# A change to a kernel

A Trainium2 kernel in Tile for eight cores. Each change is traced through the code before it is run; then its result is given, and at the end why.

## The inputs

From the reference program:

~~~python
kernel_name = 'mk_xattn_ffn_d1_seqx_r4_d55149'
~~~

The reference program's inputs, by name, type and shape, before any split over the cores:

~~~text
x: bfloat16 [16, 128, 512]
ctx_1024: bfloat16 [16, 128, 256]
fside_BxSx2_0: bfloat16 [16, 128, 2]
L0_xattn_Wq: bfloat16 [512, 512]
L0_xattn_Wkv: bfloat16 [256, 1024]
L0_xattn_Wout: bfloat16 [512, 512]
L0_xattn_bout: bfloat16 [512]
L0_ffn_gate_w: bfloat16 [16, 512]
L0_ffn_bias: bfloat16 [16]
L0_ffn_shared_w1: bfloat16 [352, 512]
L0_ffn_shared_w3: bfloat16 [352, 512]
L0_ffn_shared_w2: bfloat16 [512, 352]
L0_ffn_w1: bfloat16 [16, 352, 512]
L0_ffn_w3: bfloat16 [16, 352, 512]
L0_ffn_w2: bfloat16 [16, 512, 352]
~~~

## The kernel

This version passes the check below. Parts that the changes do not touch are left out, as marked.

~~~python
import math
import numpy as np
from concourse import bass, mybir
BF = mybir.dt.bfloat16
F32 = mybir.dt.float32
I32 = mybir.dt.int32
U32 = mybir.dt.uint32
ALU = mybir.AluOpType
ACT = mybir.ActivationFunctionType
AX = mybir.AxisListType
E_ = mybir.EngineType
NCORE = 8
H = 512
I = 352
E = 16
# ... lines 16 to 21 stand in the diff
    return {
        "x": (ax, None, None),
        "ctx_1024": (ax, None, None),
# ... lines 25 to 31 stand in the diff
    freq[1, :, 0] = -f
    freq[1, :, 1] = f
    k[:, 0:16] = freq.reshape(-1)
    k[:, 16:24] = math.pi / 2
    p = np.arange(128)
    k[:, 33] = (p // 16) % 2
    k[:, 32] = 1 - k[:, 33]
    k[:, 34] = p
# ... lines 40 to 45 stand in the diff
    out = outs[0]
    groups = [list(range(NCORE))]
    NU = SLOTS + 1
    NP = SLOTS // 2
    with (
        tc.sbuf_pool(name="const", bufs=1) as cp,
        tc.sbuf_pool(name="work", bufs=2) as wp,
        tc.sbuf_pool(name="wts", bufs=1) as rp,
        tc.psum_pool(name="pbig", bufs=3) as pbig,
        tc.psum_pool(name="pav", bufs=3) as pav,
        tc.psum_pool(name="pt", bufs=2) as pt,
    ):
        bias_bc = cp.tile([128, E], BF, name="bias_bc")
        nc.sync.dma_start(out=bias_bc[:], in_=ins["L0_ffn_bias"][:].unsqueeze(0).broadcast_to([128, E]))
        pos = cp.tile([128, NB, 2], BF, name="pos")
# ... lines 61 to 67 stand in the diff
        nc.scalar.dma_start(out=c_sb[:], in_=ins["ctx_1024"].rearrange("b p f -> p b f"))
        wkv = cp.tile([128, 2, 1024], BF, name="wkv")
        nc.sync.dma_start(out=wkv[:], in_=ins["L0_xattn_Wkv"].rearrange("(t p) n -> p t n", p=128))
        wq = cp.tile([128, 4, H], BF, name="wq")
        nc.scalar.dma_start(out=wq[:], in_=ins["L0_xattn_Wq"].rearrange("(t p) n -> p t n", p=128))
        pid = nc.sync.partition_id()
        zz = cp.tile([128, 512], BF, name="zz")
        nc.vector.memset(zz[:], 0.0)
        ident = cp.tile([128, 128], BF, name="ident")
        nc.gpsimd.memset(ident[:], 0.0)
        nc.gpsimd.affine_select(
            out=ident[:], in_=ident[:], pattern=[[-1, 128]], compare_op=ALU.not_equal, fill=1.0, base=0, channel_multiplier=1
        )
        ones = cp.tile([1, 128], BF, name="ones")
        nc.gpsimd.memset(ones[:], 1.0)
        onec = cp.tile([128, 1], BF, name="onec")
        nc.gpsimd.memset(onec[:], 1.0)
        iot = cp.tile([128, E], F32, name="iot")
        nc.gpsimd.iota(iot[:], pattern=[[1, E]], base=0, channel_multiplier=0, allow_small_or_imprecise_dtypes=True)
        def warm(n):
            for _ in range(n):
                w = pbig.tile([128, 512], F32, tag="big", name="warm")
# ... lines 90 to 94 left out
        with tc.manual_schedule(engines={E_.PE, E_.DVE, E_.Activation, E_.Pool}):
            bias_f = cp.tile([128, E], F32, name="bias_f")
            nc.vector.tensor_copy(bias_f[:], bias_bc[:])
            sbias = cp.tile([128, E], F32, name="sbias")
            sidx = cp.tile([128, E], U32, name="sidx")
            bias_r = cp.tile([128, E], F32, name="bias_r")
            nc.vector.max(sbias[:, 0:8], bias_f[:])
            nc.vector.max_index(sidx[:, 0:8], sbias[:, 0:8], bias_f[:])
            pos_f = cp.tile([128, NB, 2], F32, name="pos_f")
            nc.vector.tensor_copy(pos_f[:], pos[:])
            srec = rp.tile([128, NCORE, I + 192], BF, name="srec")
            prec = [rp.tile([128, NCORE, 2 * I + 384], BF, name=f"prec{q}") for q in range(NP)]
            def w13_ap(u, j, kt, o, n):
                if u == 0:
                    return srec[:, j * 4 + kt, o : o + n]
                q, hf = divmod(u - 1, 2)
                return prec[q][:, hf * 4 + kt, j * I + o : j * I + o + n]
            def w2_ap(u, it, n, h0, hn):
                if u == 0:
                    return srec[0:n, h0 // 64 : (h0 + hn) // 64, I + it * 64 : I + (it + 1) * 64]
                q, hf = divmod(u - 1, 2)
                o = 2 * I + it * 128
                return prec[q][0:n, hf * 4 + h0 // 128 : hf * 4 + (h0 + hn) // 128, o : o + 128]
            kcol = nc.sync.snap((pid % 4) * 128)
            half = nc.sync.snap(pid // 4)
            sn13 = rp.tile([88, 2, 4, 128], BF, name="sn13")
            sn2 = rp.tile([64, I], BF, name="sn2")
            for j, n in enumerate(("L0_ffn_shared_w1", "L0_ffn_shared_w3")):
                nc.sync.dma_start(out=sn13[:, j], in_=ins[n][:, bass.ds(kcol, 128)].rearrange("(j p) h -> p j h", p=88))
            nc.sync.dma_start(out=sn2[:], in_=ins["L0_ffn_shared_w2"][bass.ds(pid * 64, 64), :])
            pn = []
            for q in range(NP):
                e = nc.values_load(
                    sidx[0:1, bass.ds(half + 2 * q, 1)],
                    engines=[mybir.EngineType.SP],
                    min_val=0,
                    max_val=E - 1,
                    skip_runtime_bounds_check_because="index of a value within 16 biases",
                )
                n13 = rp.tile([88, 2, 4, 128], BF, name=f"pn13_{q}")
                n2 = rp.tile([128, I], BF, name=f"pn2_{q}")
                for j, n in enumerate(("L0_ffn_w1", "L0_ffn_w3")):
                    nc.sync.dma_start(
                        out=n13[:, j],
                        in_=ins[n][bass.ds(e, 1), :, bass.ds(kcol, 128)].rearrange("a (j p) h -> p (a j) h", p=88),
                    )
                nc.sync.dma_start(out=n2[:], in_=ins["L0_ffn_w2"][bass.ds(e, 1), bass.ds(kcol, 128), :].rearrange("a h i -> (a h) i"))
                pn.append((n13, n2))
            wout = cp.tile([128, 4, H], BF, name="wout")
            nc.sync.dma_start(out=wout[:], in_=ins["L0_xattn_Wout"].rearrange("(t p) n -> p t n", p=128))
            ssend = rp.tile([128, I + 192], BF, name="ssend")
            psend = [rp.tile([128, 2 * I + 384], BF, name=f"psend{q}") for q in range(NP)]
            nc.gpsimd.memset(ssend[96:128, I + 128 : I + 192], 0.0)
            for t in psend:
                nc.gpsimd.memset(t[96:128, 2 * I + 256 : 2 * I + 384], 0.0)
            pidp = nc.tensor.partition_id()
            hoff = nc.tensor.snap((pidp // 4) * 512)
            ang = cp.tile([128, NB, 2, 2, 4, 2], F32, name="ang")
            for d in range(2):
                nc.vector.tensor_mul(
                    ang[:, :, :, d].rearrange("p b t f c -> p b t (f c)"),
                    kc[:, 0:16].rearrange("p (t f) -> p t f", t=2).unsqueeze(1).broadcast_to([128, NB, 2, 8]),
                    pos_f[:, :, d : d + 1].unsqueeze(3).broadcast_to([128, NB, 2, 8]),
# ... lines 158 to 163 left out
            ki = cp.tile([128, 64], I32, name="ki")
            nc.vector.tensor_scalar(kf[:], angf, 1.0 / (2 * math.pi), None, ALU.mult)
# ... lines 166 to 169 left out
            sidx_f = cp.tile([128, E], F32, name="sidx_f")
            nc.vector.tensor_copy(sidx_f[:], sidx[:])
            red = cp.tile([128, 64], F32, name="red")
            nc.vector.scalar_tensor_tensor(red[:], kf[:], -2 * math.pi, angf, ALU.mult, ALU.add)
            perm = cp.tile([E, E], BF, name="perm")
            nc.vector.tensor_scalar(perm[:], sidx_f[0:E, :], iopf[0:E, :], None, ALU.is_equal)
            nc.vector.tensor_scalar(red[:], red[:], math.pi, -math.pi, ALU.min, ALU.max)
            tab = cp.tile([128, NB, 2, 16], BF, name="tab")
            nc.scalar.activation(tab[:].rearrange("p b t f -> p (b t f)"), red[:], ACT.Sin)
            nc.scalar.preload_act_table_set("exp_and_others")
            gate = cp.tile([E, H], BF, name="gate")
            nc.scalar.dma_start(out=gate[:], in_=ins["L0_ffn_gate_w"][:, :])
            bout = cp.tile([1, H], BF, name="bout")
            nc.scalar.dma_start(out=bout[:], in_=ins["L0_xattn_bout"][:].unsqueeze(0))
            mva = [cp.tile([128, 2], F32, name=f"mva{b}") for b in range(NB)]
            rsa = [cp.tile([128, 1], F32, name=f"rsa{b}") for b in range(NB)]
            def ln1_stats(b):
                st = wp.tile([128, 6], F32, tag="lnst", name="st")
                nc.vector.bn_stats(st[:], x_sb[:, b])
# ... lines 189 to 195 stand in the diff
                nc.gpsimd.tensor_copy(selm[:], ident[0:E, 0:E].unsqueeze(2).broadcast_to([E, E, 128]))
            selm = cp.tile([E, E, 128], BF, name="selm")
# ... lines 198 to 211 stand in the diff
            flag = cp.tile([1, 1], I32, name="flag")
            def tslot():
                return pt.tile([128, 512], BF, tag="t", name="pt")[:]
            cps, xps = {}, {}
            def c_pe(b):
                cps[b] = tslot()[:, 0:256].rearrange("p (t c) -> p t c", t=2)
                for t in range(2):
                    nc.tensor.transpose(cps[b][:, t, :], c_sb[:, b, t * 128 : (t + 1) * 128], ident[:])
            def c_dve(b):
                nc.vector.tensor_copy(cT[b][:], cps[b])
            def proj_k(b, nf=0):
                pk = pav.tile([128, H], F32, tag="a", name=f"pk{b}")
                fil(pk[:], nf)
                for t in range(2):
                    nc.tensor.matmul(pk[:], cT[b][:, t, :], wkv[:, t, 0:512], start=(t == 0), stop=(t == 1))
                nc.scalar.copy(raw[f"k{b}"][:], pk[:])
            def xn_dve(b):
                xps[b] = wp.tile([128, H], BF, tag="xn", name=f"xn{b}")
                nc.vector.tensor_scalar(xps[b][:], x_sb[:, b], mva[b][:, 0:1], rsa[b][:], ALU.subtract, ALU.mult)
            def x_pe(b):
                xn = xps[b]
                xps[b] = tslot().rearrange("p (t c) -> p t c", t=4)
                for t in range(4):
                    nc.tensor.transpose(xps[b][:, t, :], xn[:, t * 128 : (t + 1) * 128], ident[:])
            def x_dve(b):
                nc.vector.tensor_copy(xT[b][:], xps[b])
            def proj_q(b, nf=0):
                pq = pav.tile([128, H], F32, tag="a", name=f"pq{b}")
# ... lines 240 to 242 left out
                nc.scalar.copy(raw[f"q{b}"][:], pq[:])
            def front_v(b):
                pv = pav.tile([128, H], F32, tag="a", name=f"pv{b}")
                for t in range(2):
                    nc.tensor.matmul(pv[:], cT[b][:, t, :], wkv[:, t, 512:1024], start=(t == 0), stop=(t == 1))
                nc.scalar.copy(vaug[b][:, :, 0:16], pv[:].rearrange("p (h d) -> p h d", d=16))
            rots, pTs = {}, {}
            def rope_dve(nm, b, mid=None):
                r = raw[nm]
                m1 = wp.tile([128, H], BF, tag="m1", name=f"m1{nm}")
                m2 = wp.tile([128, NH, 8, 2], BF, tag="m2", name=f"m2{nm}")
                nc.vector.tensor_mul(
                    m1[:].rearrange("p (a c) -> p a c", c=16),
                    r[:].rearrange("p (a c) -> p a c", c=16),
                    tab[:, b, 0].unsqueeze(1).broadcast_to([128, NH, 16]),
# ... lines 258 to 260 left out
                for c in range(2):
                    nc.vector.tensor_mul(m2[:, :, :, c], rw[:, :, :, 1 - c], ts[:, :, c].unsqueeze(1).broadcast_to([128, NH, 8]))
                if mid:
                    mid()
                rots[nm] = rot = wp.tile([128, H], BF, tag="rot", name=f"rot{nm}")
                nc.vector.tensor_add(rot[:], m1[:], m2[:].rearrange("p a b c -> p (a b c)"))
            def rope_pe(nm):
                pTs[nm] = pT = tslot().rearrange("p (t c) -> p t c", t=4)
                for c in range(4):
                    nc.tensor.transpose(pT[:, c, :], rots[nm][:, c * 128 : (c + 1) * 128], ident[:])
            def k_even(b):
                nc.scalar.mul(kE[b][:], pTs[f"k{b}"], mask_e)
            def k_odd_act(b):
                nc.scalar.mul(kO[b][:], pTs[f"k{b}"], mask_o)
            def k_even_dve(b):
                nc.vector.tensor_scalar(kE[b][:], pTs[f"k{b}"], mask_e, None, ALU.mult)
            def k_odd(b):
                nc.vector.tensor_scalar(kO[b][:], pTs[f"k{b}"], mask_o, None, ALU.mult)
            def q_done(b):
                nc.vector.tensor_copy(qT[b][:], pTs[f"q{b}"])
            def gates():
                pg = tslot().bitcast(F32)[:, 0:64].rearrange("p (t c) -> p t c", t=4)
                for c in range(4):
                    nc.tensor.matmul(pg[:, c, :], gate[:, c * 128 : (c + 1) * 128], perm[:], start=True, stop=True)
                nc.vector.tensor_copy(gT[:], pg)
            shp = {}
            def shared_pe():
                shp[0] = wbf = pt.tile([128, 544], BF, tag="t", name="p13s")
                p13 = wbf[:, 0:352].rearrange("p (a b) -> p a b", a=4)
                flat = sn13[:].rearrange("p a j h -> p (a j h)")
                for j in range(4):
                    nc.tensor.transpose(p13[:, j, :], flat[:, bass.ds(hoff + j * 128, 128)], ident[0:88, 0:88])
                p2 = wbf[:, 352:544].rearrange("p (a b) -> p a b", a=3)
                for j, (o, n) in enumerate(ITILES):
                    nc.tensor.transpose(p2[0:n, j, :], sn2[:, o : o + n], ident[0:64, 0:64])
            def shared_send(cc):
                wbf = shp[0]
                nc.scalar.copy(ssend[:, 0 : I + 128], wbf[:, 0 : I + 128])
                nc.scalar.copy(ssend[0:96, I + 128 : I + 192], wbf[0:96, I + 128 : I + 192])
                inc = cc.remote_dma_broadcast_einops(srec[:], ssend[:], remote_sem=cc.sems[0], repeat="R p f -> S p R f")
                cc.wait_inc(cc.sems[0], inc, acquire=[srec[:]])
            p2s, p13s = {}, {}
            def pair_pe(q):
                n13, n2 = pn[q]
                p13s[q] = pt.tile([128, 704], BF, tag="t", name="p13")
                p13 = p13s[q][:].rearrange("p (a b c) -> p a b c", a=2, b=4)
                for a in range(2):
                    for j in range(4):
                        nc.tensor.transpose(p13[:, a, j, :], n13[:, a, j, :], ident[0:88, 0:88])
                p2s[q] = p2 = tslot()[:, 0:384].rearrange("p (a b) -> p a b", a=3)
                for j, (o, n) in enumerate(ITILES):
                    nc.tensor.transpose(p2[0:n, j, :], n2[:, o : o + n], ident[:])
            def pair_send(cc, q, cp13, cp2):
                d, p2 = psend[q], p2s[q]
                cp13(d[:, 0 : 2 * I], p13s[q][:])
                cp2(d[:, 2 * I : 2 * I + 256], p2[:, 0:2, :].rearrange("p a b -> p (a b)"))
                cp2(d[0:96, 2 * I + 256 : 2 * I + 384], p2[0:96, 2, :])
# ... lines 318 to 323 stand in the diff
                fil(lgs[0][:].rearrange("p a b c -> p (a b c)"), nf)
                for c2 in range(2):
                    c = cpair * 2 + c2
                    for par, kk in ((0, kE[b]), (1, kO[b])):
                        for t in range(2):
                            g = j % 2 * 2 + t
                            nc.tensor.matmul(
                                lgs[t][:, c2, par, :],
                                kk[32 * g : 32 * g + 32, c, :],
                                qT[b][32 * g : 32 * g + 32, c, :],
                                start=True,
                                stop=True,
                                tile_position=(32 * g, 0),
                            )
                for t in range(2):
                    exs[2 * j + t] = wp.tile([128, 2, 2, 128], BF, tag="ex", name="ex", bufs=6)
                    nc.scalar.activation(exs[2 * j + t][:], lgs[t][:], ACT.Exp, scale=0.25)
            def vpair(j):
                values(2 * j)
                values(2 * j + 1)
            def values(i):
                b, cpair, g = i // 8, i // 4 % 2, i % 4
                if g == 0:
                    avs[i // 4] = pav.tile([128, 16, 17], F32, tag="a", name=f"av{i // 4}")
                av = avs[i // 4]
                for c2 in range(2):
                    for par in range(2):
                        hl = c2 * 8 + g * 2 + par
                        nc.tensor.matmul(
                            av[:, hl, :], exs[i][:, c2, par, :], vaug[b][:, cpair * 16 + hl, :], start=True, stop=True
                        )
            def norm(b, cpair):
                av = avs[b * 2 + cpair]
                rec = recs[:, b * 2 + cpair, :]
                nc.vector.reciprocal(rec, av[:, :, 16])
                nc.vector.tensor_mul(
                    attn[b][:, cpair * 256 : (cpair + 1) * 256].rearrange("p (h d) -> p h d", d=16),
                    av[:, :, 0:16],
# ... lines 362 to 382 stand in the diff
                nc.vector.bn_stats(st[:], po[:])
# ... lines 384 to 407 stand in the diff
                rt = wp.tile([128, E], F32, tag="rt", name="rt")
                nc.vector.scalar_tensor_tensor(rt[:], sc[:], 0.5, sbias[:], ALU.mult, ALU.add)
                m8 = wp.tile([128, 8], F32, tag="m8", name="m8")
                i8 = wp.tile([128, 8], U32, tag="i8", name="i8")
                f8 = wp.tile([128, 2], F32, tag="f8", name="f8")
                nc.vector.max(m8[:], rt[:])
                nc.vector.max_index(i8[:], m8[:], rt[:])
                nc.vector.tensor_copy(f8[:], i8[:, 0:2])
                mk = wp.tile([128, E], F32, tag="mk", name="mk")
                nc.vector.tensor_scalar(mk[:], iot[:], f8[:, 0:1], None, ALU.is_equal)
                nc.vector.scalar_tensor_tensor(mk[:], iot[:], f8[:, 1:2], mk[:], ALU.is_equal, ALU.add)
                sel = wp.tile([128, E], F32, tag="sel", name="sel")
# ... lines 420 to 426 stand in the diff
                bad = wp.tile([128, 1], F32, tag="bad", name="bad")
                nc.vector.tensor_scalar(cl[:], rf, 1e-20, 1e15, ALU.max, ALU.min)
                nc.vector.scalar_tensor_tensor(cl[:], cl[:], 1.0, rf, ALU.mult, ALU.not_equal, accum_out=bad[:])
                nc.vector.tensor_copy(cbt[:, 1, E : E + 1], bad[:])
            def count_flag():
                pc = tslot().bitcast(F32)[0:1, 0 : E + 1]
                for b in range(NB):
                    nc.tensor.matmul(pc, onec[:], cbt[:, b, :], start=(b == 0), stop=(b == NB - 1))
                cnt = wp.tile([1, E + 1], F32, tag="cnt", name="cnt")
                nc.vector.scalar_tensor_tensor(cnt[:], pc, 0.0, kc[0:1, 52 : 52 + E + 1], ALU.not_equal, ALU.mult)
# ... lines 437 to 444 stand in the diff
            turn = [0]
            def up(u, b0, nb, between=None, defer=False):
                late = []
                n_tok = nb * 128
                tok = slice(b0 * 128, b0 * 128 + n_tok)
                if u > 0:
                    pcw = pt.tile([128, 256], F32, tag="t", name="pcw")[:, 0:n_tok]
                    nc.tensor.matmul(pcw, selm[:, u - 1, :], combf[:, tok], start=True, stop=True)
                    cw = wp.tile([128, n_tok], BF, tag="cw", name="cw")
                    nc.scalar.copy(cw[:], pcw)
                for it, (o, n) in enumerate(ITILES):
                    if between and it in between:
                        between[it]()
                    turn[0] ^= 1
                    if turn[0]:
                        pab = pbig.tile([128, 2, n_tok], F32, tag="big", name="pab")
                    else:
                        pab = pav.tile([128, 2, n_tok], F32, tag="a", name="pab")
                    for j in range(2):
                        for kt in range(4):
                            nc.tensor.matmul(
                                pab[0:n, j, :], w13_ap(u, j, kt, o, n), hTf[:, kt, tok], start=(kt == 0), stop=(kt == 3)
                            )
                    s = wp.tile([128, n_tok], BF, tag="s", name="s", bufs=4)
                    nc.scalar.activation(s[0:n], pab[0:n, 0, :], ACT.Silu)
                    def mults(s=s, n=n, it=it, pab=pab):
                        if u > 0:
                            nc.vector.tensor_mul(s[0:n], s[0:n], cw[0:n])
                        nc.vector.tensor_mul(
                            hh[u][0:n, it, b0 : b0 + nb, :].rearrange("p b t -> p (b t)"), s[0:n], pab[0:n, 1, :]
                        )
                    late.append(mults)
                    if not defer:
# ... lines 478 to 520 stand in the diff
                    ln2(b)
                    hn_dve(b)
                    x1_out(b)
# ... lines 524 to 531 stand in the diff
                    engines=[E_.SP],
                    min_val=0,
# ... lines 534 to 594 stand in the diff
                    f()
            with tc.collective(
                replica_groups=groups, shared_outs=[srec[:]] + [t[:] for t in prec], sems=NP + 1
            ) as cc:
                ln1_stats(0)
                c_pe(0)
                c_dve(0)
                c_pe(1)
                ln1_stats(1)
                xn_dve(0)
                c_dve(1)
                pool_setup()
                proj_k(0, 2)
                x_pe(0)
                proj_k(1, 2)
                x_dve(0)
                rope_dve("k0", 0)
                proj_q(0, 2)
                shared_pe()
# ... lines 614 to 638 left out
                norm(0, 0)
# ... lines 640 to 647 left out
                norm(0, 1)
                lpair(5)
                vpair(4)
                out_half(0, 1)
                lpair(6)
                pair_pe(1)
                pair_send(cc, 1, dve, dve)
                ln2(0)
                vpair(5)
                norm(1, 0)
                hn_dve(0)
                lpair(7)
                out_pre(1)
                out_half(1, 0)
                vpair(6)
                h_out(0)
                route(0)
                nc.scalar.preload_act_table(ACT.Silu)
                x1_out(0)
                pair_pe(2)
# ... lines 668 to 695 stand in the diff
            every = [cp.tile([128, NCORE, HC], BF, name=f"every{i}") for i in range(2 * NB)]
            outv = out.rearrange("(r b) p (c f) -> b c p r f", r=NCORE, b=NB, c=2)
            with tc.collective(replica_groups=groups, shared_outs=[t[:] for t in every], sems=2 * NB) as cc:
                for b in range(NB):
                    for u in range(NU - 2, NU):
                        up(u, b, 1)
                    for c in range(2):
                        i = b * 2 + c
                        y = pav.tile([128, HC], F32, tag="a", name=f"y{i}")
                        for u in range(NU):
                            for it, (o, n) in enumerate(ITILES):
                                nc.tensor.matmul(
                                    y[:],
                                    hh[u][0:n, it, b, :],
                                    w2_ap(u, it, n, c * HC, HC),
                                    start=(u == 0 and it == 0),
                                    stop=(u == NU - 1 and it == 2),
                                )
                        nc.vector.tensor_add(osb[i][:], y[:], x1[b][:, c * HC : (c + 1) * HC])
                        inc = cc.remote_dma_broadcast_einops(every[i][:], osb[i][:], remote_sem=cc.sems[i], repeat="R p f -> S p R f")
                        cc.wait_inc(cc.sems[i], inc, acquire=[every[i][:]])
            for b in range(NB):
                for c in range(2):
                    nc.sync.dma_start(out=outv[b, c], in_=every[b * 2 + c][:])
~~~

## The check

Each version is built for the chip and then run in the instruction-level simulator with its race detector on. The run must end, and the outputs must be finite and agree with the reference within bounds. A version can fail by a data race, a semaphore race, a deadlock, NaN or inf, wrong values, a read of memory that it has not written, or a refusal by the build. The simulator fills memory that was never written with NaN and refuses most reads of bytes that still belong to an earlier tile. Tile gives a tile its slot at its first write; tiles of one tag take their slots in the order in which the code first writes them, while other ready work may be reordered; a deadlock over slots is found when the kernel is built. The race detector takes semaphore waits and drains, with what follows from them, as order. Queue order serves between TensorE's matmuls and transposes, except in the row-tile case below; on another engine it does not order a compute instruction's write after an earlier compute instruction's read, whatever the distance. It also counts as data races, when nothing orders them, two engines on one PSUM bank and 32-partition quadrant, reads included; two matmuls from different row tiles of one tiling mode into one bank and quadrant; and two Pool instructions in which different Q7 cores both read or both write the same 16 partitions, the cores being counted from each operand's start partition. A wait on an engine's compute instruction covers its earlier compute instructions. Most reads of SBUF or PSUM bytes last written under another tensor's name are refused, padding included.

## Change 1, to the kernel above

~~~diff
--- before.py
+++ after.py
@@ -16,6 +16,7 @@
 NB = 2
 NH = 32
 SLOTS = 6
+EARLY = (1, 2)
 ITILES = [(0, 128), (128, 128), (256, 96)]
 def input_shard_spec():
     ax = ("core_a", "core_b", "hbm")
@@ -25,7 +26,7 @@
         "fside_BxSx2_0": (ax, None, None),
     }
 def _consts():
-    k = np.zeros((128, 69), np.float32)
+    k = np.zeros((128, 73), np.float32)
     f = 10000.0 ** (-np.arange(4) / 4.0)
     freq = np.zeros((2, 4, 2), np.float32)
     freq[0] = f[:, None]
@@ -40,6 +41,7 @@
     k[:, 35:37] = -0.5
     k[:, 52:68] = np.arange(16) + 1
     k[:, 68] = 64
+    k[p, 69 + p // 32] = 1
     return k
 def kernel(tc, ins, outs):
     nc = tc.nc
@@ -61,7 +63,7 @@
         nc.scalar.dma_start(out=pos[:], in_=ins["fside_BxSx2_0"].rearrange("b p d -> p b d"))
         x_sb = cp.tile([128, NB, H], BF, name="x_sb")
         nc.sync.dma_start(out=x_sb[:], in_=ins["x"].rearrange("b p f -> p b f"))
-        kc = cp.tile([128, 69], F32, name="kc")
+        kc = cp.tile([128, 73], F32, name="kc")
         nc.gpsimd.dma_start(out=kc[:], in_=nc.inline_tensor(_consts(), name="kconsts")[:, :])
         mask_e, mask_o, iopf, mhalf = (kc[:, 32:33], kc[:, 33:34], kc[:, 34:35], kc[:, 35:37])
         c_sb = cp.tile([128, NB, 256], BF, name="c_sb")
@@ -189,7 +191,8 @@
                 nc.vector.bn_aggr(mva[b][:], st[:])
                 nc.vector.tensor_scalar(rsa[b][:], mva[b][:, 1:2], 1e-5, None, ALU.add)
                 nc.gpsimd.tensor_tensor(rsa[b][:], rsa[b][:], mhalf[:, 0:1], ALU.pow)
-            vaug = [cp.tile([128, NH, 17], BF, name=f"v{b}") for b in range(NB)]
+            vall = cp.tile([128, NB * NH, 17], BF, name="vall")
+            vaug = [vall[:, b * NH : (b + 1) * NH, :] for b in range(NB)]
             def pool_setup():
                 for b in range(NB):
                     nc.gpsimd.memset(vaug[b][:, :, 16], 1.0)
@@ -198,14 +201,19 @@
             cT = [cp.tile([128, 2, 128], BF, name=f"cT{b}") for b in range(NB)]
             xT = [cp.tile([128, 4, 128], BF, name=f"xT{b}") for b in range(NB)]
             raw = {n: cp.tile([128, H], BF, name=f"raw{n}") for n in ("k0", "q0", "k1", "q1")}
-            qT = [cp.tile([128, 4, 128], BF, name=f"qt{b}") for b in range(NB)]
-            kE = [cp.tile([128, 4, 128], BF, name=f"ke{b}") for b in range(NB)]
-            kO = [cp.tile([128, 4, 128], BF, name=f"ko{b}") for b in range(NB)]
+            qTall = cp.tile([128, NB * 4, 128], BF, name="qt")
+            qT = [qTall[:, b * 4 : b * 4 + 4, :] for b in range(NB)]
+            kEall = cp.tile([128, NB * 4, 128], BF, name="ke")
+            kE = [kEall[:, b * 4 : b * 4 + 4, :] for b in range(NB)]
+            kOall = cp.tile([128, NB * 4, 128], BF, name="ko")
+            kO = [kOall[:, b * 4 : b * 4 + 4, :] for b in range(NB)]
             gT = cp.tile([128, 4, E], BF, name="gT")
-            x1 = [cp.tile([128, H], F32, name=f"x1_{b}") for b in range(NB)]
+            x1all = cp.tile([128, NB, H], F32, name="x1")
+            x1 = [x1all[:, b, :] for b in range(NB)]
             hT = cp.tile([128, 4, NB, 128], BF, name="hT")
             combT = cp.tile([E, NB, 128], BF, name="combT")
-            attn = [cp.tile([128, H], BF, name=f"attn{b}") for b in range(NB)]
+            attnall = cp.tile([128, NB * 4, 128], BF, name="attn")
+            attn = [attnall[:, b * 4 : b * 4 + 4, :].rearrange("p c f -> p (c f)") for b in range(NB)]
             recs = cp.tile([128, 2 * NB, 16], F32, name="recs")
             cbt = cp.tile([128, NB, E + 1], BF, name="cbt")
             nc.gpsimd.memset(cbt[:, :, E], 0.0)
@@ -318,6 +326,16 @@
                 inc = cc.remote_dma_broadcast_einops(prec[q][:], d[:], remote_sem=cc.sems[q + 1], repeat="R p f -> S p R f")
                 cc.wait_inc(cc.sems[q + 1], inc, acquire=[prec[q][:]])
             exs, avs, pos_ = {}, {}, {}
+            def key(b):
+                return b if isinstance(b, int) else "x"
+            def at(t, b):
+                if isinstance(b, int):
+                    return t[:, b]
+                return t[:, bass.ds(b, 1)].rearrange("p a f -> p (a f)")
+            def hT_at(b):
+                if isinstance(b, int):
+                    return hT[:, :, b, :]
+                return hT[:, :, bass.ds(b, 1), :].rearrange("p c a f -> p c (a f)")
             def lpair(j, nf=1):
                 b, cpair = j // 4, j // 2 % 2
                 lgs = [pbig.tile([128, 2, 2, 128], F32, tag="big", name="lg") for _ in range(2)]
@@ -362,21 +380,21 @@
                     rec.unsqueeze(2).broadcast_to([128, 16, 16]),
                 )
             def out_pre(b):
-                po = pav.tile([128, H], F32, tag="a", name=f"po{b}")
+                po = pav.tile([128, H], F32, tag="a", name=f"po{key(b)}")
                 nc.tensor.matmul(po[:], ones[:], bout[:], start=True, stop=False)
-                nc.tensor.matmul(po[:], ident[:], x_sb[:, b], start=False, stop=False)
-                pos_[b] = po
+                nc.tensor.matmul(po[:], ident[:], at(x_sb, b), start=False, stop=False)
+                pos_[key(b)] = po
             def out_half(b, h):
-                po = pos_[b]
+                po = pos_[key(b)]
                 pa = tslot()[:, 0:256].rearrange("p (t c) -> p t c", t=2)
                 for c in range(2):
-                    nc.tensor.transpose(pa[:, c, :], attn[b][:, (h * 2 + c) * 128 : (h * 2 + c + 1) * 128], ident[:])
+                    nc.tensor.transpose(pa[:, c, :], at(attnall, b * 4 + h * 2 + c), ident[:])
                 aT = wp.tile([128, 2, 128], BF, tag="aT", name="aT")
                 nc.vector.tensor_copy(aT[:], pa)
                 for c in range(2):
                     nc.tensor.matmul(po[:], aT[:, c, :], wout[:, h * 2 + c, :], start=False, stop=(h == 1 and c == 1))
             def ln2(b):
-                po = pos_[b]
+                po = pos_[key(b)]
                 st = wp.tile([128, 6], F32, tag="lnst", name="st")
                 mv = wp.tile([128, 2], F32, tag="lnmv", name="mv")
                 rs = wp.tile([128, 1], F32, tag="lnrs", name="rs")
@@ -384,24 +402,24 @@
                 nc.vector.bn_aggr(mv[:], st[:])
                 nc.vector.tensor_scalar(rs[:], mv[:, 1:2], 1e-5, None, ALU.add)
                 nc.gpsimd.tensor_tensor(rs[:], rs[:], mhalf[:, 0:1], ALU.pow)
-                lns[b] = (mv, rs)
+                lns[key(b)] = (mv, rs)
             lns, hns = {}, {}
             def hn_dve(b):
-                mv, rs = lns[b]
-                hns[b] = hn = wp.tile([128, H], BF, tag="hn", name="hn")
-                nc.vector.tensor_scalar(hn[:], pos_[b][:], mv[:, 0:1], rs[:], ALU.subtract, ALU.mult)
+                mv, rs = lns[key(b)]
+                hns[key(b)] = hn = wp.tile([128, H], BF, tag="hn", name="hn")
+                nc.vector.tensor_scalar(hn[:], pos_[key(b)][:], mv[:, 0:1], rs[:], ALU.subtract, ALU.mult)
             def x1_out(b):
-                nc.scalar.copy(x1[b][:], pos_[b][:])
+                nc.scalar.copy(at(x1all, b), pos_[key(b)][:])
             def h_out(b):
-                hn = hns[b]
+                hn = hns[key(b)]
                 ph = tslot().rearrange("p (t c) -> p t c", t=4)
                 for c in range(4):
                     nc.tensor.transpose(ph[:, c, :], hn[:, c * 128 : (c + 1) * 128], ident[:])
-                nc.vector.tensor_copy(hT[:, :, b, :], ph)
+                nc.vector.tensor_copy(hT_at(b), ph)
             def route(b):
                 pl = tslot().bitcast(F32)[:, 0:E]
                 for c in range(4):
-                    nc.tensor.matmul(pl, hT[:, c, b, :], gT[:, c, :], start=(c == 0), stop=(c == 3))
+                    nc.tensor.matmul(pl, hT_at(b)[:, c, :], gT[:, c, :], start=(c == 0), stop=(c == 3))
                 sc = wp.tile([128, E], F32, tag="sc", name="sc")
                 nc.scalar.activation(sc[:], pl, ACT.Tanh, scale=0.5)
                 nc.vector.tensor_scalar(sc[:], sc[:], 1.0, 1e-8, ALU.add, ALU.max)
@@ -420,7 +438,7 @@
                 ssum = wp.tile([128, 1], F32, tag="ssum", name="ssum")
                 nc.vector.scalar_tensor_tensor(sel[:], sc[:], 1.0, mk[:], ALU.mult, ALU.mult, accum_out=ssum[:])
                 nc.vector.reciprocal(ssum[:], ssum[:])
-                nc.vector.tensor_scalar(cbt[:, b, 0:E], sel[:], ssum[:], None, ALU.mult)
+                nc.vector.tensor_scalar(at(cbt, b)[:, 0:E], sel[:], ssum[:], None, ALU.mult)
             def usage_flag():
                 cl = wp.tile([128, 64], F32, tag="cl", name="cl")
                 rf = recs[:].rearrange("p a h -> p (a h)")
@@ -437,8 +455,8 @@
                 nc.vector.tensor_reduce(flag[:], cnt[:], AX.X, ALU.max)
             def route_b(b):
                 pcb = tslot()[0:E, 0:128]
-                nc.tensor.transpose(pcb, cbt[:, b, 0:E], ident[:])
-                nc.vector.tensor_copy(combT[:, b, :], pcb)
+                nc.tensor.transpose(pcb, at(cbt, b)[:, 0:E], ident[:])
+                nc.vector.tensor_copy(at(combT, b), pcb)
             hTf = hT[:].rearrange("p c b t -> p c (b t)")
             combf = combT[:].rearrange("p b t -> p (b t)")
             hh = [cp.tile([128, 3, NB, 128], BF, name=f"hh{u}") for u in range(NU)]
@@ -478,43 +496,44 @@
                         late.pop()()
                 return late
             ENG = [E_.PE, E_.DVE, E_.Activation, E_.Pool, E_.SP]
-            def load_flag():
+            lim = cp.tile([1, 2], I32, name="lim")
+            keep = cp.tile([E, 1], F32, name="keep")
+            nc.gpsimd.memset(lim[:, 0:1], SLOTS)
+            nc.gpsimd.memset(keep[:], 1.0)
+            def load_reg(ap, top):
                 return nc.values_load(
-                    flag[:], engines=ENG, min_val=0, max_val=64, skip_runtime_bounds_check_because="a slot count or 64"
+                    ap, engines=ENG, min_val=0, max_val=top, skip_runtime_bounds_check_because="a slot count or 64"
                 )
-            def exact_attention(b):
-                for hf in range(2):
-                    av = pav.tile([128, 16, 17], F32, tag="a", name="xav")
-                    for hl in range(16):
-                        h = hf * 16 + hl
-                        c, g, par = h // 8, h % 8 // 2, h % 2
-                        lg = pbig.tile([128, 128], F32, tag="big", name="xlg")
-                        kk = (kE, kO)[par][b]
-                        nc.tensor.matmul(
-                            lg[:],
-                            qT[b][32 * g : 32 * g + 32, c, :],
-                            kk[32 * g : 32 * g + 32, c, :],
-                            start=True,
-                            stop=True,
-                            tile_position=(32 * g, 0),
-                        )
-                        mx = wp.tile([128, 1], F32, tag="xmx", name="xmx")
-                        nc.vector.tensor_reduce(mx[:], lg[:], AX.X, ALU.max)
-                        nc.vector.tensor_scalar(mx[:], mx[:], -0.25, None, ALU.mult)
-                        ex = wp.tile([128, 128], BF, tag="xex", name="xex")
-                        nc.scalar.activation(ex[:], lg[:], ACT.Exp, bias=mx[:], scale=0.25)
-                        pe = tslot()[:, 0:128]
-                        nc.tensor.transpose(pe, ex[:], ident[:])
-                        eT = wp.tile([128, 128], BF, tag="xeT", name="xeT")
-                        nc.vector.tensor_copy(eT[:], pe)
-                        nc.tensor.matmul(av[:, hl, :], eT[:], vaug[b][:, h, :], start=True, stop=True)
-                    avs[b * 2 + hf] = av
-                    norm(b, hf)
+            def exact_heads(bc):
+                av = pav.tile([128, 8, 17], F32, tag="a", name="xav")
+                for hl in range(8):
+                    g, kk = hl // 2, (kEall, kOall)[hl % 2]
+                    lg = pbig.tile([128, 128], F32, tag="big", name="xlg")
+                    kh = wp.tile([128, 128], BF, tag="xkh", name="xkh")
+                    nc.vector.tensor_scalar(kh[:], at(kk, bc), kc[:, 69 + g : 70 + g], None, ALU.mult)
+                    nc.tensor.matmul(lg[:], at(qTall, bc), kh[:], start=True, stop=True)
+                    mx = wp.tile([128, 1], F32, tag="xmx", name="xmx")
+                    nc.vector.tensor_reduce(mx[:], lg[:], AX.X, ALU.max)
+                    nc.vector.tensor_scalar(mx[:], mx[:], -0.25, None, ALU.mult)
+                    ex = wp.tile([128, 128], BF, tag="xex", name="xex")
+                    nc.scalar.activation(ex[:], lg[:], ACT.Exp, bias=mx[:], scale=0.25)
+                    pe = tslot()[:, 0:128]
+                    nc.tensor.transpose(pe, ex[:], ident[:])
+                    eT = wp.tile([128, 128], BF, tag="xeT", name="xeT")
+                    nc.vector.tensor_copy(eT[:], pe)
+                    nc.tensor.matmul(av[:, hl, :], eT[:], at(vall, bc * 8 + hl), start=True, stop=True)
+                rec = wp.tile([128, 8], F32, tag="xrec", name="xrec")
+                nc.vector.reciprocal(rec[:], av[:, :, 16])
+                nc.vector.tensor_mul(
+                    at(attnall, bc).rearrange("p (h d) -> p h d", d=16),
+                    av[:, :, 0:16],
+                    rec[:].unsqueeze(2).broadcast_to([128, 8, 16]),
+                )
             def exact_front():
-                for b in range(NB):
-                    exact_attention(b)
+                with tc.For_i(0, NB * 4) as bc:
+                    exact_heads(bc)
                 nc.scalar.preload_act_table(ACT.Silu)
-                for b in range(NB):
+                with tc.For_i(0, NB) as b:
                     out_pre(b)
                     out_half(b, 0)
                     out_half(b, 1)
@@ -524,8 +543,11 @@
                     h_out(b)
                     route(b)
                     route_b(b)
-                nc.vector.memset(cbt[:, 1, E : E + 1], 0.0)
-                count_flag()
+                for u in EARLY:
+                    nc.vector.memset(hh[u][:], 0.0)
+                nc.vector.memset(lim[:, 0:1], 0)
+                nc.vector.memset(flag[:], E)
+                nc.vector.memset(keep[:], 0.0)
             def extra_slot(s):
                 e = nc.values_load(
                     sidx[0:1, bass.ds(s, 1)],
@@ -534,61 +556,63 @@
                     max_val=E - 1,
                     skip_runtime_bounds_check_because="index of a value within 16 biases",
                 )
-                r13 = rp.tile([88, 2, 4, H], BF, name="r13")
+                r13 = rp.tile([88, 4, 2, H], BF, name="r13")
                 for j, nme in enumerate(("L0_ffn_w1", "L0_ffn_w3")):
                     nc.sync.dma_start(
-                        out=r13[:, j], in_=ins[nme][bass.ds(e, 1), :, :].rearrange("a (j p) h -> p (a j) h", p=88)
+                        out=r13[:, :, j], in_=ins[nme][bass.ds(e, 1), :, :].rearrange("a (j p) h -> p (a j) h", p=88)
                     )
-                r2 = rp.tile([128, 4, I], BF, name="r2")
-                nc.sync.dma_start(out=r2[:], in_=ins["L0_ffn_w2"][bass.ds(e, 1), :, :].rearrange("a (t p) i -> p (a t) i", p=128))
-                t13 = rp.tile([128, 4, 2, I], BF, name="t13")
-                for kt in range(4):
-                    for j in range(2):
-                        pw = tslot()[:, 0:352].rearrange("p (a b) -> p a b", a=4)
-                        for q in range(4):
-                            nc.tensor.transpose(pw[:, q, :], r13[:, j, q, kt * 128 : (kt + 1) * 128], ident[0:88, 0:88])
-                        nc.vector.tensor_copy(t13[:, kt, j, :].rearrange("p (a b) -> p a b", a=4), pw)
+                r2 = rp.tile([128, 4, 384], BF, name="r2")
+                nc.vector.memset(r2[:, :, I:384], 0.0)
+                nc.sync.dma_start(
+                    out=r2[:, :, 0:I], in_=ins["L0_ffn_w2"][bass.ds(e, 1), :, :].rearrange("a (t p) i -> p (a t) i", p=128)
+                )
+                t13 = rp.tile([128, 8, 384], BF, name="t13")
+                nc.vector.memset(t13[:, :, I:384], 0.0)
+                with tc.For_i(0, 8) as jk:
+                    pw = tslot()[:, 0:352].rearrange("p (a b) -> p a b", a=4)
+                    for q in range(4):
+                        flat = r13[:, q].rearrange("p j (k c) -> p (j k) c", c=128)
+                        nc.tensor.transpose(pw[:, q, :], at(flat, jk), ident[0:88, 0:88])
+                    nc.vector.tensor_copy(at(t13, jk)[:, 0:I].rearrange("p (a b) -> p a b", a=4), pw)
+                pcw = pt.tile([128, 256], F32, tag="t", name="xcw")
+                nc.tensor.matmul(pcw[:], at(selm, s), combf[:], start=True, stop=True)
+                xcw = rp.tile([128, 256], BF, name="xcws")
+                nc.scalar.copy(xcw[:], pcw[:])
                 t2 = rp.tile([128, 3, H], BF, name="t2")
-                for it, (o, n) in enumerate(ITILES):
+                hx = rp.tile([128, 3, 256], BF, name="hx")
+                with tc.For_i(0, 3) as it:
                     pw = tslot()
                     for q in range(4):
-                        nc.tensor.transpose(pw[0:n, q * 128 : (q + 1) * 128], r2[:, q, o : o + n], ident[:])
-                    nc.vector.tensor_copy(t2[0:n, it, :], pw[0:n])
-                pcw = pt.tile([128, 256], F32, tag="t", name="xcw")
-                nc.tensor.matmul(
-                    pcw[:], selm[:, bass.ds(s, 1), :].rearrange("p a b -> p (a b)"), combf[:], start=True, stop=True
-                )
-                cw = wp.tile([128, 256], BF, tag="cw", name="xcws")
-                nc.scalar.copy(cw[:], pcw[:])
-                hx = rp.tile([128, 3, 256], BF, name="hx")
-                for it, (o, n) in enumerate(ITILES):
+                        nc.tensor.transpose(pw[:, q * 128 : (q + 1) * 128], r2[:, q, bass.ds(it * 128, 128)], ident[:])
+                    nc.vector.tensor_copy(at(t2, it), pw)
                     pab = pbig.tile([128, 2, 256], F32, tag="big", name="xab")
                     for j in range(2):
                         for kt in range(4):
                             nc.tensor.matmul(
-                                pab[0:n, j, :], t13[:, kt, j, o : o + n], hTf[:, kt, :], start=(kt == 0), stop=(kt == 3)
+                                pab[:, j, :],
+                                t13[:, j * 4 + kt, bass.ds(it * 128, 128)],
+                                hTf[:, kt, :],
+                                start=(kt == 0),
+                                stop=(kt == 3),
                             )
                     sl = wp.tile([128, 256], BF, tag="s", name="xs", bufs=4)
-                    nc.scalar.activation(sl[0:n], pab[0:n, 0, :], ACT.Silu)
-                    nc.vector.tensor_mul(sl[0:n], sl[0:n], cw[0:n])
-                    nc.vector.tensor_mul(hx[0:n, it, :], sl[0:n], pab[0:n, 1, :])
-                for b in range(NB):
+                    nc.scalar.activation(sl[:], pab[:, 0, :], ACT.Silu)
+                    nc.vector.tensor_mul(sl[:], sl[:], xcw[:])
+                    nc.vector.tensor_mul(at(hx, it), sl[:], pab[:, 1, :])
+                with tc.For_i(0, NB) as b:
                     y = pav.tile([128, H], F32, tag="a", name="xy")
-                    for it, (o, n) in enumerate(ITILES):
-                        nc.tensor.matmul(
-                            y[:], hx[0:n, it, b * 128 : (b + 1) * 128], t2[0:n, it, :], start=(it == 0), stop=(it == 2)
-                        )
-                    nc.vector.tensor_add(x1[b][:], x1[b][:], y[:])
-            def rare_paths(redo):
-                used = load_flag()
-                with tc.If(used > SLOTS, preferred_fallthrough_block=False):
-                    with tc.If(used > E, preferred_fallthrough_block=False):
+                    for it in range(3):
+                        nc.tensor.matmul(y[:], hx[:, it, bass.ds(b * 128, 128)], t2[:, it, :], start=(it == 0), stop=(it == 2))
+                    nc.vector.tensor_add(at(x1all, b), at(x1all, b), y[:])
+            def rare_paths():
+                used = load_reg(flag[:], 64)
+                with tc.If(used > SLOTS, preferred_fallthrough_block=True):
+                    with tc.If(used > E):
                         exact_front()
-                        redo()
-                    used2 = load_flag()
-                    with tc.For_i(SLOTS, E) as s:
-                        with tc.If(used2 > s):
-                            extra_slot(s)
+                    first, last = load_reg(lim[:, 0:1], SLOTS), load_reg(flag[:], E)
+                    with tc.For_i(first, last) as s:
+                        extra_slot(s)
+                    nc.vector.tensor_scalar(combf[:], combf[:], keep[:], None, ALU.mult)
             act, dve = nc.scalar.copy, nc.vector.tensor_copy
             def run(fs):
                 for f in fs:
@@ -668,28 +692,23 @@
                 vpair(7)
                 norm(1, 1)
                 pair_send(cc, 2, dve, dve)
-                late = up(0, 0, 1, defer=True)
+                late = up(1, 0, 1, defer=True)
                 out_half(1, 1)
                 route_b(0)
                 run(late)
                 ln2(1)
                 hn_dve(1)
-                up(1, 0, 1)
+                up(2, 0, 1)
                 h_out(1)
                 route(1)
-                up(0, 1, 1)
+                usage_flag()
                 route_b(1)
                 up(1, 1, 1)
+                count_flag()
+                up(2, 1, 1)
                 x1_out(1)
-                usage_flag()
-            up(2, 0, 2)
-            count_flag()
-            up(3, 0, 2)
-            def redo():
-                for u in range(4):
-                    up(u, 0, 2)
-            rare_paths(redo)
-            for u in range(4, NU - 2):
+                rare_paths()
+            for u in [u for u in range(NU - 2) if u not in EARLY]:
                 up(u, 0, 2)
             HC = H // 2
             osb = [cp.tile([128, HC], BF, name=f"osb{i}") for i in range(2 * NB)]
~~~

### Trace

1. Hunks in order.
   - `EARLY = (1, 2)` is added. `_consts` widens from 69 to 73 columns, and `k[p, 69 + p // 32] = 1` fills columns 69 to 72. `kc` widens to match.
   - `vaug`, `qT`, `kE`, `kO`, `x1` and `attn` become views of single tiles `vall`, `qTall`, `kEall`, `kOall`, `x1all` and `attnall`.
   - Helpers `key`, `at` and `hT_at` are added. `out_pre`, `out_half`, `ln2`, `hn_dve`, `x1_out`, `h_out`, `route` and `route_b` use them.
   - `lim` and `keep` are new. `load_flag` becomes `load_reg`.
   - `exact_attention` becomes `exact_heads(bc)` under `tc.For_i`. `exact_front` then zeroes `hh[1]`, `hh[2]`, `lim` and `keep`, and sets `flag` to 16.
   - `extra_slot` is rewritten with runtime loops and 384-column padding.
   - `rare_paths` takes no `redo` and loops from `first` to `last`.
   - In the main order, `up(0, 0, 1, defer=True)` becomes `up(1, 0, 1, defer=True)`, `up(1, 0, 1)` becomes `up(2, 0, 1)`, and `up(1, 1, 1)` and `up(2, 1, 1)` are the second-block calls. `usage_flag`, `count_flag` and `rare_paths()` move into the collective block. The later loop covers u = 0, 3, 4.

2. Constants. `p // 32` for p = 0..127 is 0..3, so the columns are 69..72, inside 73. `kc[:, 69 + g : 70 + g]` with g = `hl // 2` in 0..3 reads those. `kc[0:1, 52 : 52 + E + 1]` reads 52..68, as before. This closes.

3. Views. `vaug[b]` is rows b*32 to b*32+31 of `vall`. In the rare path, head h = c*8 + hl of block b is row b*32 + c*8 + hl, which is bc*8 + hl for bc = b*4 + c. That is what `at(vall, bc * 8 + hl)` takes. `attnall` row b*4 + h*2 + c is the old column range (h*2 + c)*128 of `attn[b]`. `norm` writes `attn[b][:, cpair*256 : ...]`, rows cpair*2 and cpair*2+1, and `out_half(b, h)` reads rows h*2 and h*2+1. Written and read names agree, since both are the one tile `attnall`. `x1[b]` is a view of `x1all`, written by `x1_out` and read by the final add. This closes.

4. Does `at` keep shapes? With an int, `x_sb[:, b]` is [128, 512] and `cbt[:, b]` is [128, 17], cut to 0:16. `combT[:, b]` is [16, 128]. `hT_at(b)` is [128, 4, 128], and `[:, c, :]` gives [128, 128]. With a register, the size-1 dim is folded in, giving the same shapes. Dim 0 stays the partition dim throughout. This closes.

5. `lim` and `keep`. `nc.gpsimd.memset(lim[:, 0:1], SLOTS)` writes the only column read, and `keep[:]` is written whole. Both are written before `rare_paths`, and Pool writes SBUF only. This closes.

6. Exact heads. `kh` is `kEall` or `kOall` row bc times the mask of quadrant g, so the 128-row contraction with `qTall` keeps only that head. Both operands of the matmul take all 128 partitions from partition 0, so different row tiles do not meet in one bank. `av` is [128, 8, 17] fp32, 544 bytes, inside one 2 KiB bank. This closes on the arithmetic.

7. Extra slot. `r13` is [88, 4, 2, 512], and `r13[:, q]` viewed as 8 rows of 128 has row jk = j*4 + k. `t13[:, jk, 0:352]` is filled by the loop and 352..383 by memset. The last trip, it = 2, reads 256..383, all written. `r2` columns 352..383 are zeroed, so rows 96..127 of `t2[:, 2]` are zero. `hx` there is silu(0) * cw * 0 = 0. This closes.

8. Rare-path totals. With `used` in 7..16, `first` is 6 and `last` is `used`, `keep` is 1 and `combf` is unchanged. With `used` 64, `hh[1]` and `hh[2]` are zeroed, the loop runs 0..15, and `combf` is then multiplied by 0. Later `up(u)` for u = 3..6 then gives zero, and u = 0 uses no weight. The sum is consistent.

9. Main order, traced with real arguments. Before the change the first call was `up(0, 0, 1, defer=True)`, followed by `out_half(1, 1)`, `route_b(0)`. After it, the order is:
   `late = up(1, 0, 1, defer=True)`
   `out_half(1, 1)`
   `route_b(0)`
   `run(late)`
   Inside `up` with u = 1, b0 = 0, nb = 1: `tok = slice(0, 128)`, and the branch `if u > 0:` is now taken. It emits `nc.tensor.matmul(pcw, selm[:, u - 1, :], combf[:, tok], start=True, stop=True)` and then `nc.scalar.copy(cw[:], pcw)`. Does `defer` postpone these? No: only `mults` goes into `late`. The matmul is emitted at the call.

10. Who writes `combf[:, 0:128]` before that matmul? `combf` is `combT[:].rearrange("p b t -> p (b t)")`. `combT` is a `cp` tile with no memset in the printed lines. Its writers there are `nc.vector.tensor_copy(at(combT, b), pcb)` in `route_b(b)`, and the `keep` multiply, which comes at the end. `route(0)` came earlier, but it writes `cbt`, not `combT`. The call `route_b(0)` is two lines after `up(1, 0, 1, ...)`. The left-out stretches of the main order end before `route(0)`, and `cbt[:, 0, 0:E]`, which `route_b(0)` needs, is first produced by `route(0)`. So an earlier useful call there is not possible.

11. Could the scheduler move the copy ahead? The block is `tc.manual_schedule` with PE and DVE among its engines. Dependencies follow the order in which the code makes accesses, so the later `combT` write is ordered after the earlier read, not before it. The old order met no such read, because u = 0 skips the branch and `up(1, 0, 1)` came after `route_b(0)`.

12. Effect. The matmul contracts 16 partitions of `combT[:, 0, :]` that nothing has written. `combT` gets its slot only at its first write, which comes later. If the read went through, the NaN fill would pass by `pcw` and `cw` into `s` and `hh[1]`, and from there into `y`. The read itself is the earlier fault.

13. Remaining calls. `up(2, 0, 1)` follows `route_b(0)`, and `up(1, 1, 1)` and `up(2, 1, 1)` follow `route_b(1)`, so their `combf` columns are written. `usage_flag` follows `norm(1, 1)`, and `count_flag` follows `route(1)` and `usage_flag`, so `cbt` is complete. `x1_out(1)` precedes `rare_paths()`.

14. Weighing. The views, constants and rare path close on the arithmetic. The read of `combT` block 0 before `route_b(0)` lies on the common path on every core and every schedule. The forecast is a read of never-written memory, with NaN in the outputs as its consequence if the read were let through.

Verdict before the run: it reads memory that it has not written, or goes out of bounds (chance of passing: 3 in 100).

### Result

The version read memory that it had not written, or went out of bounds.

~~~text
concourse.bass_interp.WorkerFailure: Worker process crashed during simulation: 2 (exit code 1), 3 (exit code 1), 4 (exit code 1), 5 (exit code 1), 6 (exit code 1), 7 (exit code 1)
Worker 2 raised RuntimeError: Attempt to read data for sbuf tensor combT_263 (id: 69) accessed memory that's uninitialized
(The other workers' errors are in this exception's `raised`, and on stderr.)
~~~

## Trying a fix

Step 10 already found the fault: `combT_263` is the tile `combT`, and worker 2 was refused the read that `up(1, 0, 1, defer=True)` makes through `combf[:, 0:128]` before `route_b(0)` has written that block. The message lists workers 2 to 7 and prints only worker 2's error.

~~~diff
--- before.py
+++ after.py
@@ -693,7 +693,7 @@
                 norm(1, 1)
                 pair_send(cc, 2, dve, dve)
+                route_b(0)
                 late = up(1, 0, 1, defer=True)
                 out_half(1, 1)
-                route_b(0)
                 run(late)
                 ln2(1)
~~~

`route_b(0)` now writes all 16 partitions of block 0 before the `pcw` matmul, and `route(0)` has already filled its source `cbt`. The tag `t` still has 2 slots, and each tile in it is released by a copy placed earlier than the next claim, so no slot cycle appears. The later `up` calls already follow their `route_b`. The remaining risk is a second fault in the moved `rare_paths()` with its nested runtime loops, which the early stop hid. Chance of passing: 77 in 100.

The patched version passed the check.

The run confirms that the swap closes the fault; the patched version was not run on a chip. It cures the order. PE now issues the transpose of `route_b(0)` before the deferred call's matmuls. The forecast's "released by a copy placed earlier than the next claim" is false: `pair_pe` claims two `t` tiles before `pair_send` copies either.

## Why change 1 failed

The rule is the check's own: a version can fail by a read of memory that it has not written. `defer` holds back only `mults`, so the `pcw` matmul keeps the place of the call. The old kernel was protected because its deferred call was `up(0, 0, 1, defer=True)`, which skips `if u > 0:`, and `up(1, 0, 1)` followed `route_b(0)`.

A chip would be harmed too. By the code, the weights `cw` of u = 1 (`selm[:, 0, :]`, slot 0) for block 0 would come from stale SBUF bytes, and `hh[1]` with them (not run).

The trace in hindsight. The forecast was right. Steps 9 and 10 decided it.

Step 1 is false in "`usage_flag`, `count_flag` and `rare_paths()` move into the collective block": `usage_flag()` already stood inside that block, as its last call, and only moves earlier in it. `count_flag` and `rare_paths` do move in. The forecast does not rest on this.

The failing run says nothing of the rare path of steps 6 to 8. The patched version was built with it and passed, but the result does not show whether its arms were taken.

To carry over. When a helper is called with a different argument or from a different place, list which instructions it emits at the call, also when it defers part of its work, and check that each operand those read already has its writer.
